# Node MLP regrouped into blocks that hold 64 partitions from each half of the nodes, with new piece scheduling and x-load timing

A Trainium2 kernel in Tile, reviewed for correctness before it was run.

## The reference

~~~python
import numpy as np
import jax
import jax.numpy as jnp
def _softmax(x, axis=-1):
    return jax.nn.softmax(x, axis=axis)
def _gelu(x):
    return jax.nn.gelu(x, approximate=True)
def _silu(x):
    return jax.nn.silu(x)
def _sigmoid(x):
    return jax.nn.sigmoid(x)
def _layernorm(x, axis=-1, eps=1e-05):
    m = jnp.mean(x, axis=axis, keepdims=True)
    v = jnp.var(x, axis=axis, keepdims=True)
    return (x - m) / jnp.sqrt(v + eps)
def _scatter_add(tgt, idx, src, axis=0):
    return tgt.at[idx].add(src)
def _segment_sum(src, seg, n):
    return jax.ops.segment_sum(src, seg, n)
kernel_name = 'mk_gnn_preln_d1_gnn_r8_08bc4e'
def setup_inputs(seed: int=0):
    np.random.seed(seed)
    _w = jnp.asarray
    def _rec_inputs():
        import jax
        import jax.numpy as jnp
        _gk = jax.random.key(seed)
        x = -0.0003713 + 1 * jax.random.normal(jax.random.fold_in(_gk, 1), (12500, 128), jnp.float32)
        _s = jax.random.randint(jax.random.fold_in(_gk, 2), (200000,), 0, 12500, jnp.int32)
        _d = jax.random.randint(jax.random.fold_in(_gk, 3), (200000,), 0, 12500, jnp.int32)
        _loop = jnp.arange(12500, dtype=jnp.int32)
        src = jnp.concatenate([_s, _d, _loop])
        dst = jnp.concatenate([_d, _s, _loop])
        _o = jnp.argsort(dst, stable=True)
        src = src[_o]
        dst = dst[_o]
        edge_attr_48 = -4.21973e-05 + 0.999841 * jax.random.normal(jax.random.fold_in(_gk, 12), (412500, 48), jnp.float32)
        return (x, src, dst, edge_attr_48)
    x, src, dst, edge_attr_48 = _rec_inputs()
    def _L0_gnn_setup():
        import jax, jax.numpy as jnp
        import numpy as np
        N_NODES = 12500
        N_EDGES = 200000
        NODE_DIM = 128
        EDGE_DIM = 48
        GLOBAL_DIM = 64
        N_GRAPHS = 64
        HIDDEN = 256
        key = jax.random.key(seed)
        ks = jax.random.split(key, 9)
        nodes = jax.random.normal(ks[0], (N_NODES, NODE_DIM), dtype=jnp.float32)
        edges = jax.random.normal(ks[1], (N_EDGES, EDGE_DIM), dtype=jnp.float32)
        edge_index = jax.random.randint(ks[2], (2, N_EDGES), 0, N_NODES, dtype=jnp.int64)
        batch = jnp.sort(jax.random.randint(ks[3], (N_NODES,), 0, N_GRAPHS, dtype=jnp.int64))
        graph_globals = jax.random.normal(ks[4], (N_GRAPHS, GLOBAL_DIM), dtype=jnp.float32)
        in_dim = NODE_DIM + EDGE_DIM + GLOBAL_DIM
        s1 = 1.0 / np.sqrt(in_dim)
        s2 = 1.0 / np.sqrt(HIDDEN)
        W1 = jax.random.uniform(ks[5], (in_dim, HIDDEN), minval=-s1, maxval=s1, dtype=jnp.float32)
        b1 = jax.random.uniform(ks[6], (HIDDEN,), minval=-s1, maxval=s1, dtype=jnp.float32)
        W2 = jax.random.uniform(ks[7], (HIDDEN, NODE_DIM), minval=-s2, maxval=s2, dtype=jnp.float32)
        b2 = jax.random.uniform(ks[8], (NODE_DIM,), minval=-s2, maxval=s2, dtype=jnp.float32)
        return {'nodes': nodes, 'edges': edges, 'edge_index': edge_index, 'batch': batch, 'graph_globals': graph_globals, 'W1': W1, 'b1': b1, 'W2': W2, 'b2': b2}
    _L0_gnn_all = _L0_gnn_setup()
    _L0_gnn_in = {k: v for k, v in _L0_gnn_all.items() if k in ('graph_globals', 'W1', 'b1', 'W2', 'b2')}
    del _L0_gnn_all
    return {'x': x, 'src': src, 'dst': dst, 'edge_attr_48': edge_attr_48, 'L0_gnn_graph_globals': _L0_gnn_in['graph_globals'], 'L0_gnn_W1': _L0_gnn_in['W1'], 'L0_gnn_b1': _L0_gnn_in['b1'], 'L0_gnn_W2': _L0_gnn_in['W2'], 'L0_gnn_b2': _L0_gnn_in['b2']}
def reference(x, src, dst, edge_attr_48, L0_gnn_graph_globals, L0_gnn_W1, L0_gnn_b1, L0_gnn_W2, L0_gnn_b2):
    import jax
    import jax.numpy as jnp
    def _L0_gnn_ref(nodes, edges, edge_index, batch, graph_globals, W1, b1, W2, b2):
        import jax, jax.numpy as jnp
        import numpy as np
        N_NODES = 12500
        N_EDGES = 200000
        NODE_DIM = 128
        EDGE_DIM = 48
        GLOBAL_DIM = 64
        N_GRAPHS = 64
        HIDDEN = 256
        recv = edge_index[1]
        agg = jax.ops.segment_sum(edges, recv, num_segments=N_NODES)
        u = graph_globals[batch]
        x = jnp.concatenate([nodes, agg, u], axis=1)
        h = jax.nn.relu(x @ W1 + b1)
        return h @ W2 + b2
    edge_index = jnp.stack([src, dst])
    batch0 = jnp.zeros((12500,), jnp.int32)
    h = jnp.maximum(_layernorm(x, axis=-1), 0.0)
    x = x + _L0_gnn_ref(h, edge_attr_48, edge_index, batch0, L0_gnn_graph_globals, L0_gnn_W1, L0_gnn_b1, L0_gnn_W2, L0_gnn_b2)
    return x
_drawn_inputs = setup_inputs
def setup_inputs(seed=0):
    import zlib
    import numpy as np
    out = dict(_drawn_inputs(seed))
    spreads = {}
    factors = {'L0_gnn_b1': 4.149}
    for name, (base, spread) in spreads.items():
        noise = np.random.default_rng([zlib.crc32(name.encode()), seed]).standard_normal(out[name].shape)
        drawn = base * np.exp(spread * noise) if base else spread * noise
        out[name] = jnp.asarray(drawn.astype(out[name].dtype))
    for name, factor in factors.items():
        out[name] = (out[name] * factor).astype(out[name].dtype)
    return out
~~~

## The kernel before

This version passed the check below.

~~~python
from contextlib import ExitStack
import concourse.bass as bass
import concourse.tile as tile
from concourse import mybir
from concourse.bass import ds
from concourse.masks import make_identity
from concourse._compat import with_exitstack
F32 = mybir.dt.float32
I32 = mybir.dt.int32
AF = mybir.ActivationFunctionType
OP = mybir.AluOpType
AX = mybir.AxisListType
DVE = mybir.EngineType.DVE
P = 128
EPS = 1e-5
@with_exitstack
def kernel_body(
    ctx: ExitStack,
    tc: tile.TileContext,
    x: bass.AP,
    dst: bass.AP,
    edge_attr: bass.AP,
    graph_globals: bass.AP,
    W1: bass.AP,
    b1: bass.AP,
    W2: bass.AP,
    b2: bass.AP,
    out: bass.AP,
):
    nc = tc.nc
    N, D = x.shape
    E, DE = edge_attr.shape
    G = graph_globals.shape[1]
    H = W1.shape[1]
    T = 8
    CE = P * T
    CG = 6
    GE = CG * CE
    SLIM, WIDE = 37, 44
    OFF = [-100, -69, 1 - SLIM, 0, 25, 57]
    WID = [WIDE, WIDE, SLIM, SLIM, WIDE, WIDE]
    PAD = -OFF[0]
    WG = OFF[-1] - OFF[0] + WID[-1]
    WA = 64
    HI = 64
    K2 = HI + DE
    NCH = -(-E // CE)
    NFULL = E // CE
    TAIL = E - NFULL * CE
    C0 = [0, NCH // 2, NCH]
    NI = -(-(C0[2] - C0[1]) // CG)
    NG = 2 * NI
    begins = [0, 2] + list(range(8, NI, 9)) + [NI]
    NB = len(begins) - 1
    IB = max(b - a for a, b in zip(begins, begins[1:]))
    assert -(-C0[1] // CG) == NI
    GB = P // CG * CG
    NH = H // P
    R = 4
    BN = R * P
    XBUFS = 4
    CL = 2
    PF = 15
    GSTEP = N * GE / E
    LEAST = int(GSTEP / 2) - 40
    sizes = [R] * (N // BN // 2 - 1) + [2, 2]
    NP = len(sizes)
    MID = sum(sizes) * P
    NM = N - 2 * MID
    END = MID + NM
    assert NM % R == 0 and NM < BN
    blocks = []
    for k, r in enumerate(sizes):
        a = sum(sizes[:k]) * P
        blocks += [(a, P, r), (END + a, P, r)]
    blocks.append((MID, NM // R, R))
    pairs = [[2 * k, 2 * k + 1] for k in range(NP)] + [[2 * NP]]
    shift = [PAD, -MID]
    LOW = [0, MID - OFF[0]]
    chunks = [min(CG, C0[s + 1] - C0[s] - i * CG) for s in range(2) for i in range(NI)]
    HIGH = [END - OFF[n - 1] - WID[n - 1] for n in chunks[:NI]] + [N - 1] * NI
    assert LOW[1] + OFF[0] + shift[1] == 0
    NC = max(max(h - LOW[g // NI] for g, h in enumerate(HIGH)) + WG, END + PAD + WA)
    BEGIN = [N * C0[s] * CE / E for s in range(2)]
    ready = [min(NI - 1, max(
        int(-(-(blocks[j][0] + blocks[j][2] * P + PAD + 1 - LEAST - BEGIN[s]) // GSTEP)) - 1
        for s, j in enumerate(pairs[k]))) for k in range(NP)]
    ctx.enter_context(tc.manual_schedule())
    const = ctx.enter_context(tc.tile_pool(name="const", bufs=1))
    big = ctx.enter_context(tc.tile_pool(name="big", bufs=1))
    psum = ctx.enter_context(tc.tile_pool(name="ps_agg", bufs=1, space=bass.MemoryType.PSUM))
    pst = ctx.enter_context(tc.tile_pool(name="ps_t", bufs=1, space=bass.MemoryType.PSUM))
    psh = ctx.enter_context(tc.tile_pool(name="ps_h", bufs=3, space=bass.MemoryType.PSUM))
    pso = ctx.enter_context(tc.tile_pool(name="ps_o", bufs=2, space=bass.MemoryType.PSUM))
    dp = ctx.enter_context(tc.tile_pool(name="dst", bufs=1))
    xp = ctx.enter_context(tc.tile_pool(name="x", bufs=XBUFS))
    sp = ctx.enter_context(tc.tile_pool(name="stats", bufs=1))
    mp = ctx.enter_context(tc.tile_pool(name="mlp", bufs=2))
    edge_ctx = ExitStack()
    ep = edge_ctx.enter_context(tc.tile_pool(name="edges", bufs=PF))
    ohp = edge_ctx.enter_context(tc.tile_pool(name="oh", bufs=2))
    aggT = big.tile([P, NC], F32)
    brow = const.tile([1, NB, 2 * IB * CG], F32)
    lo_i = const.tile([1, NG], I32)
    lo_f = const.tile([1, NG], F32)
    far_lo = const.tile([1, NG], F32)
    span = const.tile([P, NB, 2], F32)
    base = const.tile([P, NB, 2], F32)
    bad = const.tile([1, 1], I32)
    def load_edges(e, c0, n):
        f = min(n, NFULL - c0)
        if f:
            nc.sync.dma_start(
                e[:, :f], edge_attr[c0 * CE:(c0 + f) * CE].rearrange("(c p t) d -> p c (t d)", p=P, t=T))
        if f < n:
            last = TAIL // T
            nc.gpsimd.memset(e[:, f], 0.0)
            nc.sync.dma_start(
                e[:last, f], edge_attr[NFULL * CE:NFULL * CE + last * T].rearrange("(p t) d -> p (t d)", t=T))
            if TAIL % T:
                nc.sync.dma_start(
                    e[last:last + 1, f, :(TAIL % T) * DE],
                    edge_attr[None, NFULL * CE + last * T:E].rearrange("a t d -> a (t d)"))
    edges, hots, rels = {}, {}, {}
    e_loads = sorted(
        (c - C0[s], s, c, min(1 if s and c == C0[1] else CL, C0[s + 1] - c))
        for s in range(2) for c in C0[1:1 + s] + list(range(C0[s] + s, C0[s + 1], CL)))
    def next_edges():
        if e_loads:
            _, s, c, n = e_loads.pop(0)
            e = ep.tile([P, CL, T * DE], F32, name="e")
            load_edges(e, c, n)
            for k in range(n):
                edges[c + k] = (e[:, k], k == n - 1)
    def load_chunks(di, at, c, n, queue):
        full = max(0, min(n, NFULL - c))
        queue.dma_start(di[at:at + full], dst[c * CE:(c + full) * CE].rearrange("(c e) -> c e", e=CE))
        if full < n:
            for q in range(0, CE, TAIL):
                m = min(TAIL, CE - q)
                queue.dma_start(di[at + full:at + n, q:q + m], dst[None, E - m:E])
    def rows_of_block(b):
        return [sum(chunks[s * NI + begins[b]:s * NI + begins[b + 1]]) for s in range(2)]
    rows_in = [sum(rows_of_block(b)) for b in range(NB)]
    def load_dst(b, queue):
        di = dp.tile([P, CE], I32, name="di", bufs=2)
        at = 0
        for s, n in enumerate(rows_of_block(b)):
            load_chunks(di, at, C0[s] + begins[b] * CG, n, queue)
            at += n
        return di
    def rows_of(ap, a, m, r):
        return ap[a:a + m * r].rearrange("(p r) d -> p (r d)", p=m)
    xs, xts, xns, xbs, hTs, hids, pos = {}, {}, {}, {}, {}, {}, {}
    x_loads = []
    def load_x(k):
        if k >= len(pairs):
            return
        xt = xp.tile([P, 2, R * D], F32, name="xt")
        xts[k] = xt
        def load(i, j):
            a, m, r = blocks[j]
            f = m - m % 16
            nc.gpsimd.dma_start(xt[:f, i, :r * D], rows_of(x, a, f, r))
            if f < m:
                nc.gpsimd.dma_start(xt[f:m, i, :r * D], rows_of(x, a + f * r, m - f, r))
        for i, j in enumerate(pairs[k]):
            xs[j] = xt[:, i].rearrange("p (r d) -> p r d", d=D)
            x_loads.append((k, lambda i=i, j=j: load(i, j), step))
    came = {}
    def next_x(late=0):
        if x_loads and x_loads[0][2] <= step - late:
            k, load, _ = x_loads.pop(0)
            load()
            came[k] = step
    first = const.tile([1, NG], I32)
    first0 = const.tile([1, 2, begins[1]], I32)
    w1h = const.tile([D, H], F32)
    w1a = const.tile([P, H], F32)
    w1u = const.tile([G, H], F32)
    w2 = const.tile([P, NH, D], F32)
    b1_sb = const.tile([P, NH], F32)
    u = const.tile([G, 1], F32)
    b2_sb = const.tile([P, D], F32)
    bias = const.tile([P, NH], F32)
    with nc.allow_non_contiguous_dma(reason="a few hundred numbers, once"):
        begin = begins[1]
        nc.sync.dma_start(
            first0, dst[:2 * C0[1] * CE].rearrange("(a s e) -> a s e", a=1, s=2)[:, :, GE // 2:begin * GE:GE])
    dis = {0: load_dst(0, nc.scalar)}
    for i in range(PF):
        next_edges()
        if i == 1:
            dis[1] = load_dst(1, nc.sync)
    zero = const.tile([P, 1], F32)
    nc.gpsimd.memset(zero, 0.0)
    eps = const.tile([P, 1], F32)
    nc.gpsimd.memset(eps, EPS)
    offs = const.tile([1, CG], F32)
    cols = const.tile([1, 2 * IB, CG], F32)
    for k in range(CG):
        nc.gpsimd.memset(offs[:, k:k + 1], float(-OFF[k]))
        nc.gpsimd.memset(cols[:, :, k:k + 1], float(1 - WID[k]))
    cols = cols.rearrange("a i k -> a (i k)")
    one = const.tile([1, 1], F32)
    nc.gpsimd.memset(one, 1.0)
    ident = const.tile([P, P], F32)
    make_identity(nc, ident)
    iota = const.tile([P, WIDE], F32)
    nc.gpsimd.iota(iota, pattern=[[1, WIDE]], base=0, channel_multiplier=0,
                   allow_small_or_imprecise_dtypes=True)
    with nc.allow_non_contiguous_dma(reason="a few hundred numbers, once"):
        for s in range(2):
            mid0 = C0[s] * CE
            n = min(NI, (E - mid0) // GE)
            nc.gpsimd.dma_start(
                first[:, s * NI:s * NI + n],
                dst[mid0:mid0 + n * GE].rearrange("(a g e) -> a g e", a=1, e=GE)[:, :, GE // 2])
            for i in range(n, NI):
                m = mid0 + i * GE + GE // 2
                assert m < E
                nc.gpsimd.dma_start(first[:, s * NI + i:s * NI + i + 1], dst[None, m:m + 1])
    low = const.tile([1, NG], F32)
    high = const.tile([1, NG], F32)
    for s in range(2):
        nc.gpsimd.memset(low[:, s * NI:(s + 1) * NI], float(LOW[s]))
        nc.gpsimd.memset(high[:, s * NI:(s + 1) * NI], float(HIGH[s * NI]))
        if HIGH[(s + 1) * NI - 1] != HIGH[s * NI]:
            nc.gpsimd.memset(high[:, (s + 1) * NI - 1:(s + 1) * NI], float(HIGH[(s + 1) * NI - 1]))
    last_cols = const.tile([1, 2 * IB * CG], F32)
    at = 0
    for n in rows_of_block(NB - 1):
        nc.gpsimd.tensor_copy(last_cols[:, at:at + n], cols[:, :n])
        at += n
    for c in range(0, 2048, 1024):
        nc.gpsimd.memset(aggT[:, c:c + 1024], 0.0)
    step = -4
    for k in range(XBUFS):
        load_x(k)
    next_x()
    next_x()
    nc.gpsimd.memset(w1a, 0.0)
    with nc.allow_non_contiguous_dma(reason="a few hundred numbers, once"):
        nc.gpsimd.dma_start(w1h, W1[0:D])
        nc.gpsimd.dma_start(w1u, W1[D + DE:D + DE + G])
        nc.gpsimd.dma_start(u, graph_globals[0:1].rearrange("a g -> g a"))
        nc.gpsimd.dma_start(b1_sb, b1.rearrange("(a p) -> p a", p=P))
        nc.gpsimd.dma_start(w1a[0:DE], W1[D:D + DE])
        nc.gpsimd.dma_start(w1a[HI:K2], W1[D:D + DE])
        nc.gpsimd.dma_start(w2, W2.rearrange("(a p) d -> p a d", p=P))
        nc.gpsimd.dma_start(b2_sb, b2[None, :].to_broadcast([P, D]))
    for c in range(2048, NC, 1024):
        nc.gpsimd.memset(aggT[:, c:min(c + 1024, NC)], 0.0)
    least = const.tile([1, NG], F32)
    nc.gpsimd.iota(least, pattern=[[0, 2], [1, NI]], base=0, channel_multiplier=0,
                   allow_small_or_imprecise_dtypes=True)
    nc.gpsimd.memset(span, 0.0)
    warm = const.tile([P, 1], F32)
    nc.scalar.activation(warm, eps, AF.Sqrt, bias=eps)
    acc = []
    for i in range(2):
        ps = psum.tile([P, 512], F32, name=f"ps{i}")
        nc.vector.memset(ps, 0.0)
        acc.append(ps)
    spare = pso.tile([P, R, D], F32, name="po")
    def stir(n):
        for _ in range(n):
            nc.tensor.matmul(spare[:, 0], ident, ident, start=True, stop=True)
    Q = 4 * T
    def hot(i, s, k, t):
        c = ((k % 2) * 2 + s) * T + t
        if k // 2 == 1:
            return hots[i][:, c * SLIM:(c + 1) * SLIM]
        at = Q * SLIM + (k // 4 * Q + c) * WIDE
        return hots[i][:, at:at + WIDE]
    def onehot(i, pairs_of, half=None):
        if i >= NI:
            return
        if i not in hots:
            hots[i] = ohp.tile([P, Q * (SLIM + 2 * WIDE)], F32, name="oh")
        b = max(b for b in range(NB) if begins[b] <= i)
        r = rels[b][:, i - begins[b]]
        pairs_of = [h for h in pairs_of if 2 * h < max(chunks[i], chunks[NI + i])]
        if not pairs_of:
            return
        n = len(pairs_of)
        w = SLIM if pairs_of[0] == 1 else WIDE
        at = 0 if pairs_of[0] == 1 else Q * (SLIM + pairs_of[0] // 2 * WIDE)
        q = slice(0, Q) if half is None else slice(half * Q // 2, (half + 1) * Q // 2)
        m = q.stop - q.start
        nc.vector.tensor_tensor(
            hots[i][:, at:at + n * Q * w].rearrange("p (h q w) -> p h q w", h=n, w=w)[:, :, q],
            iota[:, None, None, :w].to_broadcast([P, n, m, w]),
            r[:, pairs_of[0]:pairs_of[-1] + 1:2, q][:, :, :, None].to_broadcast([P, n, m, w]), OP.is_equal)
    def contract(i, k):
        ps = acc[i % len(acc)]
        o = OFF[k] - OFF[0]
        groups = [(s, s * NI + i, C0[s] + i * CG + k) for s in range(2) if k < chunks[s * NI + i]]
        for t in range(T):
            for s, g, c in groups:
                nc.tensor.matmul(
                    ps[s * HI:s * HI + DE, o:o + WID[k]], edges[c][0][:, t * DE:(t + 1) * DE],
                    hot(i, s, k, t), start=(k == 0 and t == 0),
                    stop=(k == chunks[g] - 1 and t == T - 1), skip_group_check=True)
        for s, g, c in groups:
            if edges.pop(c)[1]:
                next_edges()
    def add(s, i):
        g = s * NI + i
        wg = OFF[chunks[g] - 1] - OFF[0] + WID[chunks[g] - 1]
        _, at = nc.values_load_multi_w_load_instructions(
            lo_i[0:1, g:g + 1], engines=[DVE], min_val=0, max_val=HIGH[g] - LOW[s],
            skip_runtime_bounds_check_because="clamped on the chip")
        h = slice(s * HI, s * HI + DE)
        to = aggT[h, ds(at[0], wg)]
        nc.vector.tensor_tensor(to, to, acc[i % len(acc)][h, :wg], OP.add)
    def first_nodes(b):
        at = 0
        for s, n in enumerate(rows_of_block(b)):
            g = s * NI + begins[b]
            m = -(-n // CG)
            nc.vector.tensor_tensor(
                brow[:, b, at:at + m * CG].rearrange("a (i k) -> a i k", k=CG),
                offs[:, None, :].to_broadcast([1, m, CG]),
                (first[:, g:g + m] if b else first0[:, s])[:, :, None].to_broadcast([1, m, CG]), OP.subtract)
            at += n
    def first_columns():
        nc.vector.tensor_tensor(lo_f, first, low, OP.max)
        nc.vector.tensor_tensor(lo_f, lo_f, high, OP.min)
        nc.vector.tensor_tensor(lo_i, lo_f, low, OP.subtract)
        nc.vector.tensor_tensor(far_lo, first, lo_f, OP.subtract)
        nc.vector.tensor_tensor(far_lo, far_lo, far_lo, OP.mult)
    def shift_dst(b, di):
        rows = rows_in[b]
        ra, rb = rows_of_block(b)
        pb = pst.tile([P, 2], F32, name="pt")
        nc.tensor.matmul(pb[:rows, 0:1], brow[:, b, :rows], one, start=True, stop=True)
        nc.tensor.matmul(pb[:rows, 1:2], (cols if b < NB - 1 else last_cols)[:, :rows], one, start=True, stop=True)
        nc.scalar.copy(base[:rows, b], pb[:rows])
        df = dp.tile([P, CE], F32, name="df", bufs=2)
        nc.scalar.activation(df[:rows], di[:rows], AF.Identity, bias=base[:rows, b, 0:1])
        return df
    def spread(b, df, parts=(0, 1), start=False):
        ra, rb = rows_of_block(b)
        if 0 in parts:
            rels[b] = dp.tile([P, IB, CG // 2, 4 * T], F32, name="rel", bufs=2)
            if b == NB - 1:
                nc.gpsimd.memset(rels[b][:, NI - 1 - begins[b]], 0.0)
        rv = rels[b].rearrange("p i h (k s t) -> p s t (i h k)", s=2, t=T)
        q = T // 2
        for t0 in [a * q for a in parts]:
            own = start and t0
            pt = turn_dst(df, ra + rb, t0, *((psh, "ph") if own else (pst, "pt")))
            nc.scalar.copy(rv[:, 0, t0:t0 + q, :ra], pt[:, :, :ra])
            (nc.vector.tensor_copy if start else nc.scalar.copy)(rv[:, 1, t0:t0 + q, :rb], pt[:, :, ra:ra + rb])
    def turn_dst(df, rows, t0, pool, name):
        dv = df.rearrange("c (p t) -> c t p", t=T)
        pt = pool.tile([P, T // 2, P], F32, name=name)
        for t in range(T // 2):
            nc.tensor.transpose(pt[:, t, :rows], dv[:rows, t0 + t, :], ident[:rows, :rows])
        return pt[:, :, :rows]
    def check_dst(b, df):
        rows = rows_in[b]
        for s, sign in ((0, -1.0), (1, 1.0)):
            far = dp.tile([P, CE], F32, name="far")
            nc.scalar.activation(far[:rows], df[:rows], AF.Relu, bias=(zero, base[:, b, 1:2])[s][:rows], scale=sign,
                                 accum_out=span[:rows, b, s:s + 1])
    def decide():
        wcol = const.tile([P, 1], F32)
        wrow = const.tile([1, P + 2 * NG], F32)
        wmax = const.tile([1, 1], F32)
        for s in range(2):
            h = least[:, s * NI:(s + 1) * NI]
            nc.vector.tensor_scalar(h, h, GSTEP, BEGIN[s] + LEAST, OP.mult, OP.add)
        nc.vector.tensor_tensor(wrow[:, P:P + NG], least, first, OP.subtract)
        nc.vector.tensor_copy(wrow[:, P + NG:], far_lo)
        nc.vector.tensor_reduce(wcol, span.rearrange("p b s -> p (b s)"), AX.X, OP.max)
        pw = pst.tile([1, P], F32, name="pt")
        nc.tensor.transpose(pw, wcol, ident)
        nc.vector.tensor_copy(wrow[:, :P], pw)
        nc.vector.tensor_reduce(wmax, wrow, AX.X, OP.max)
        nc.vector.tensor_scalar(bad, wmax, 0.0, 1.0, OP.max, OP.min)
    def first_bias():
        pb = pst.tile([P, NH], F32, name="pt")
        for a in range(NH):
            nc.tensor.matmul(pb[:, a:a + 1], w1u[:, a * P:(a + 1) * P], u, start=True, stop=True)
        nc.vector.tensor_tensor(bias, pb, b1_sb, OP.add)
    parts = []
    def normalization(k):
        js = pairs[k]
        _, m, nr = blocks[js[0]]
        q = len(js) * nr
        st = sp.tile([P, 2 * R, 6], F32, name="st", bufs=2)
        sc = sp.tile([P, 2 * R], F32, name="sc", bufs=2)
        sh = sp.tile([P, 2 * R], F32, name="sh", bufs=2)
        su = sp.tile([P, 2 * R], F32, name="su")
        def variance():
            me, qe, mo, qo = [st[:m, :q, i] for i in (1, 2, 4, 5)]
            di = sp.tile([P, 2 * R], F32, name="df2")
            va = sp.tile([P, 2 * R], F32, name="va")
            nc.vector.tensor_tensor(di[:m, :q], me, mo, OP.subtract)
            nc.vector.tensor_tensor(va[:m, :q], qe, qo, OP.add)
            nc.vector.tensor_tensor(su[:m, :q], me, mo, OP.add)
            nc.vector.tensor_tensor(di[:m, :q], di[:m, :q], di[:m, :q], OP.mult)
            nc.vector.scalar_tensor_tensor(va[:m, :q], di[:m, :q], D / 4.0, va[:m, :q], OP.mult, OP.add)
            nc.scalar.activation(sc[:m, :q], va[:m, :q], AF.Sqrt, bias=eps[:m], scale=1.0 / D)
        def finish():
            nc.vector.reciprocal(sc[:m, :q], sc[:m, :q])
            nc.vector.scalar_tensor_tensor(sh[:m, :q], su[:m, :q], -0.5, sc[:m, :q], OP.mult, OP.mult)
        def row(i, j, r):
            if r == 0:
                xns[j] = mp.tile([P, R, D], F32, name="xn")
            c = i * nr + r
            nc.scalar.activation(xns[j][:m, r], xs[j][:m, r], AF.Relu, bias=sh[:m, c:c + 1], scale=sc[:m, c:c + 1])
        for i, j in enumerate(js):
            for r in range(nr):
                parts.append((k, None, lambda i=i, j=j, r=r: nc.vector.bn_stats(st[:m, i * nr + r, :], xs[j][:m, r, :])))
        parts.append((k, None, variance))
        parts.append((k, None, finish))
        for i, j in enumerate(js):
            for r in range(nr):
                parts.append((k, j, lambda i=i, j=j, r=r: row(i, j, r)))
    def transpose(j):
        _, m, nr = blocks[j]
        pt = pst.tile([P, R, P], F32, name="pt")
        xn = xns.pop(j)
        for r in range(nr):
            nc.tensor.transpose(pt[:, r, :m], xn[:m, r], ident[:m, :m])
        hT = mp.tile([P, BN], F32, name="hT", bufs=4)
        hTs[j] = hT[:, :m * nr]
        nc.scalar.copy(hTs[j].rearrange("d (p r) -> d p r", r=nr), pt[:, :nr, :m].rearrange("d r p -> d p r"))
    phs = {}
    def hidden_x(k, a, j):
        _, m, nr = blocks[j]
        if a == 0:
            hids[j] = mp.tile([P, NH, R, P], F32, name="hid", bufs=4)
            js = pairs[k]
            if j == js[0]:
                n = len(js)
                xb = mp.tile([P, 2, R, D], F32, name="xb", bufs=2)
                nc.vector.tensor_tensor(xb[:m, :n, :nr], xts[k].rearrange("p i (r d) -> p i r d", d=D)[:m, :n, :nr],
                                        b2_sb[:m, None, None, :].to_broadcast([m, n, nr, D]), OP.add)
                for n, q in enumerate(js):
                    xbs[q] = xb[:, n]
        phs[j, a] = psh.tile([P, BN], F32, name="ph")
        for c in (0, HI):
            nc.tensor.matmul(phs[j, a][c:c + HI, :nr * m], w1h[:, a * P + c:a * P + c + HI], hTs[j],
                             start=True, stop=False, skip_group_check=True)
    def hidden_sums(k, a):
        js = pairs[k]
        if len(js) == 2:
            for s, j in enumerate(js):
                at = blocks[j][0] + shift[s]
                n = blocks[j][2] * P
                h = slice(s * HI, s * HI + DE)
                for c in (0, HI):
                    nc.tensor.matmul(phs[j, a][c:c + HI, :n], w1a[h, a * P + c:a * P + c + HI], aggT[h, at:at + n],
                                     start=False, stop=True, skip_group_check=True)
        else:
            for c in (0, HI):
                nc.tensor.matmul(phs[js[0], a][c:c + HI, :NM], w1a[:K2, a * P + c:a * P + c + HI], mid[:K2],
                                 start=False, stop=True, skip_group_check=True)
        for j in js:
            _, m, nr = blocks[j]
            nc.scalar.activation(hids[j][:, a, :nr, :m], phs.pop((j, a))[:, :nr * m].rearrange("h (p r) -> h r p", r=nr),
                                 AF.Relu, bias=bias[:, a:a + 1])
    def output(j, r):
        _, m, nr = blocks[j]
        if r == 0:
            pos[j] = pso.tile([P, R, D], F32, name="po")
        for a in range(NH):
            for c in range(0, m, HI):
                k = min(m, c + HI)
                nc.tensor.matmul(pos[j][c:k, r], hids[j][:, a, r, c:k], w2[:, a], start=(a == 0), stop=(a == NH - 1),
                                 skip_group_check=True)
        if r == nr - 1:
            late.append(j)
    def store(j):
        a0, m, nr = blocks[j]
        ot = mp.tile([P, R, D], F32, name="ot")
        nc.vector.tensor_tensor(ot[:m, :nr], pos.pop(j)[:m, :nr], xbs.pop(j)[:m, :nr], OP.add)
        k = m - m % 16
        od = ot[:, :nr].rearrange("p r d -> p (r d)")
        nc.sync.dma_start(rows_of(out, a0, k, nr), od[:k])
        if k < m:
            nc.sync.dma_start(rows_of(out, a0 + k * nr, m - k, nr), od[k:m])
    mid = big.tile([P, NM], F32)
    def copy_middle(s):
        at = MID + shift[s]
        h = slice(s * HI, s * HI + DE if s else HI)
        nc.scalar.copy(mid[h], aggT[h, at:at + NM])
    order = [j for js in pairs for j in js]
    early = [(at, 0.9, lambda j=j: turn(j)) for at, j in zip((11, 13, 20, 22), order)]
    pieces = early[:2]
    for k, js in enumerate(pairs):
        at = CG * ((ready + [NI - 1])[k] + 1) + 2
        nxt = pairs[k + 2] if k + 2 < len(pairs) else []
        if len(js) == 1:
            pieces.append((at, 0.0, lambda: copy_middle(0)))
        us = 0.9 * blocks[js[0]][2] / R
        parts_of = [(at - (8 if k else 12), us, lambda k=k, a=a, j=j: hidden_x(k, a, j)) for a in range(NH) for j in js]
        sums = [(at, us, lambda k=k, a=a: hidden_sums(k, a)) for a in range(NH)]
        m = len(js)
        pieces += parts_of[:m + 1] + (early[2:] if k == 0 else []) + sums[:1] + parts_of[m + 1:] + sums[1:]
        for s in range(2):
            if s < len(nxt):
                pieces.append((at, 0.9 * blocks[nxt[s]][2] / R, lambda j=nxt[s]: turn(j)))
            if s < len(js):
                for r in range(blocks[js[s]][2]):
                    pieces.append((at, 0.45, lambda j=js[s], r=r: output(j, r)))
    late = []
    begun = 0
    turned = -1
    freed = 0
    def next_part(force=False):
        nonlocal begun
        if not parts and begun < len(pairs) and (force or (
                begun in came and not any(q == begun for q, _, _ in x_loads) and came[begun] <= step - 8)):
            while x_loads and x_loads[0][0] <= begun:
                next_x()
            normalization(begun)
            begun += 1
        if parts and (force or parts[0][1] is None or turned >= pairs[max(parts[0][0] - 1, 0)][-1]
                      or parts[0][0] == 0):
            parts.pop(0)[2]()
    def normalized(j):
        return begun > j // 2 and all(q is None or q > j for _, q, _ in parts) and not (
            parts and parts[0][0] <= j // 2 and parts[0][1] is None)
    def turn(j):
        nonlocal turned
        while not normalized(j):
            next_part(True)
        transpose(j)
        turned = j
    def pop_piece():
        nonlocal freed
        pieces.pop(0)[2]()
        if freed < len(pairs) and xbs and max(xbs) >= pairs[freed][-1]:
            load_x(freed + XBUFS)
            freed += 1
    def store_late():
        while late:
            store(late.pop(0))
    stir(4)
    first_nodes(0)
    dfs = {0: shift_dst(0, dis[0])}
    stir(5)
    spread(0, dfs[0], start=True)
    stir(3)
    for h in range(3):
        for half in range(2):
            onehot(0, (h,), half)
    first_nodes(1)
    plan = {}
    def at_step(i, k, f):
        plan.setdefault(CG * i + k, []).append(f)
    def do_shift(b):
        dfs[b] = shift_dst(b, dis[b])
    def do_load(b):
        dis[b] = load_dst(b, nc.sync)
    for b in range(1, NB):
        i = begins[b]
        if b > 1:
            at_step(max(begins[b - 1], i - 7), 4, lambda b=b: do_load(b))
        at_step(max(0, i - 3), 2, lambda b=b: do_shift(b))
        at_step(max(0, i - 2), 4, lambda b=b: spread(b, dfs[b], (0,)))
        at_step(i - 1, 0, lambda b=b: spread(b, dfs[b], (1,)))
    for b in range(NB):
        at_step(begins[b] + (3 if b else 1), 5, lambda b=b: check_dst(b, dfs[b]))
    at_step(0, 3, first_columns)
    at_step(0, 5, lambda: [first_nodes(b) for b in range(2, NB)])
    at_step(1, 3, first_bias)
    at_step(2, 0, lambda: nc.gpsimd.memset(mid, 0.0))
    at_step(NI - 6, 0, lambda: copy_middle(1))
    at_step(NI - 1, 3, decide)
    credit = 0.0
    for step in range(CG * NI + 3):
        i, k = divmod(step, CG)
        if i < NI:
            contract(i, k)
        for f in plan.get(step, []):
            f()
        if step % 3 == 2:
            next_x(1)
        if k == 0:
            if i > 0:
                add(0, i - 1)
                add(1, i - 1)
        if k == 0:
            hots.pop(i - 1, None)
            onehot(i + 1, (0, 2))
        if k == 2:
            onehot(i + 1, (1,))
        store_late()
        for _ in range(2 if step % 2 or step < 20 else 1):
            next_part()
        credit = min(credit + 0.72, 1.2)
        n = len(pieces)
        while pieces and pieces[0][0] <= step and pieces[0][1] <= credit:
            credit -= pieces[0][1]
            pop_piece()
        if n == len(pieces) and step < 26:
            stir(1)
    while pieces:
        pop_piece()
        store_late()
    edge_ctx.close()
    isbad = nc.values_load(bad[0:1, 0:1], min_val=0, max_val=1,
                           skip_runtime_bounds_check_because="clamped to 0..1 on the chip")
    with tc.If(isbad >= 1):
        with tc.tile_pool(name="any", bufs=1) as ap:
            lo_row = ap.tile([1, P], I32, name="lo_row")
            hi_row = ap.tile([1, P], I32, name="hi_row")
            iota_a = ap.tile([P, WA], F32, name="iota_a")
            nc.gpsimd.iota(iota_a, pattern=[[1, WA]], base=0, channel_multiplier=0,
                           allow_small_or_imprecise_dtypes=True)
            nc.gpsimd.memset(aggT, 0.0)
            def windows(s, e_view, r_view, c):
                low_s, high_s = (0, END - 1) if s == 0 else (END, N - 1)
                lo, hi = [nc.values_load(row[0:1, c], min_val=low_s, max_val=high_s,
                                         skip_runtime_bounds_check_because="clamped on the chip")
                          for row in (lo_row, hi_row)]
                r = ap.tile([P, T], F32, name="r")
                nc.vector.tensor_scalar(r, r_view, float(WA), None, OP.add)
                with tc.For_i(lo, hi + 1, WA) as at:
                    at = nc.s_assert_within(at, low_s, high_s, skip_runtime_bounds_check_because="at most hi")
                    nc.vector.tensor_scalar(r, r, float(-WA), None, OP.add)
                    oh = ap.tile([P, T, WA], F32, name="oh2")
                    nc.vector.tensor_tensor(oh, iota_a[:, None, :].to_broadcast([P, T, WA]),
                                            r[:, :, None].to_broadcast([P, T, WA]), OP.is_equal)
                    h = slice(s * HI, s * HI + DE)
                    ps = acc[0][h, :WA]
                    for t in range(T):
                        nc.tensor.matmul(ps, e_view[:, t * DE:(t + 1) * DE], oh[:, t, :],
                                         start=(t == 0), stop=(t == T - 1))
                    to = aggT[h, ds(at + shift[s], WA)]
                    nc.vector.tensor_tensor(to, to, ps, OP.add)
            for s, (low_s, high_s) in enumerate(((0, END - 1), (END, N - 1))):
                for c0 in range(0, NCH, GB):
                    rows = min(GB, NCH - c0)
                    di = dp.tile([P, CE], I32, name="di", bufs=2)
                    load_chunks(di, 0, c0, rows, nc.sync)
                    df = dp.tile([P, CE], F32, name="df", bufs=2)
                    nc.vector.tensor_copy(df[:rows], di[:rows])
                    ends = ap.tile([P, 2], F32, name="ends")
                    nc.vector.tensor_reduce(ends[:rows, 0:1], df[:rows], AX.X, OP.min)
                    nc.vector.tensor_reduce(ends[:rows, 1:2], df[:rows], AX.X, OP.max)
                    nc.vector.tensor_scalar(ends[:rows], ends[:rows], float(low_s), float(high_s), OP.max, OP.min)
                    nc.vector.tensor_scalar(df[:rows], df[:rows], ends[:rows, 0:1], None, OP.subtract)
                    for q, row in ((0, lo_row), (1, hi_row)):
                        pr = pst.tile([1, P], F32, name="pt")
                        nc.tensor.transpose(pr[:, :rows], ends[:rows, q:q + 1], ident[:rows, :rows])
                        nc.vector.tensor_copy(row[:, :rows], pr[:, :rows])
                    rel = ap.tile([P, P, T], F32, name="rel")
                    for t0 in (0, T // 2):
                        nc.scalar.copy(rel[:, :rows, t0:t0 + T // 2].rearrange("p c t -> p t c"),
                                       turn_dst(df, rows, t0, pst, "pt"))
                    full = min(rows, NFULL - c0)
                    with tc.For_i(0, full, 1) as c:
                        e = ap.tile([P, T * DE], F32, name="e2")
                        nc.sync.dma_start(
                            e, edge_attr[ds(c * CE + c0 * CE, CE)].rearrange("(p t) d -> p (t d)", t=T))
                        windows(s, e, rel[:, ds(c, 1), :].rearrange("p c t -> p (c t)"), ds(c, 1))
                    if full < rows:
                        e = ap.tile([P, 1, T * DE], F32, name="e3")
                        load_edges(e, NFULL, 1)
                        windows(s, e[:, 0], rel[:, full, :], slice(full, full + 1))
        for s in range(2):
            copy_middle(s)
        for k, js in enumerate(pairs):
            load_x(k)
            while x_loads:
                next_x()
            normalization(k)
            while parts:
                parts.pop(0)[2]()
            for j in js:
                transpose(j)
            for a in range(NH):
                for j in js:
                    hidden_x(k, a, j)
                hidden_sums(k, a)
            for j in js:
                for r in range(blocks[j][2]):
                    output(j, r)
                store_late()
_INS = ["x", "dst", "edge_attr_48", "L0_gnn_graph_globals", "L0_gnn_W1", "L0_gnn_b1", "L0_gnn_W2", "L0_gnn_b2"]
_OUTS = [((12500, 128), "float32")]
def kernel(**inputs):
    import numpy as _np
    import concourse.bacc as _bacc
    import concourse.tile as _tile
    from concourse import mybir as _mybir
    from concourse.bass_utils import run_bass_kernel_spmd as _run
    nc = _bacc.Bacc("TRN2", target_bir_lowering=False, num_devices=1)
    arrays, args = {}, []
    for name in _INS:
        a = _np.ascontiguousarray(inputs[name])
        arrays[f"in_{name}_dram"] = a
        args.append(nc.dram_tensor(f"in_{name}_dram", a.shape, _mybir.dt.from_np(a.dtype), kind="ExternalInput").ap())
    for i, (shape, dtype) in enumerate(_OUTS):
        dt = _mybir.dt.from_np(_np.dtype(dtype))
        args.append(nc.dram_tensor(f"out_{i}_dram", shape, dt, kind="ExternalOutput").ap())
    with _tile.TileContext(nc) as tc:
        kernel_body(tc, *args)
    r = _run(nc, [arrays], core_ids=[0])
    got = tuple(r.results[0][f"out_{i}_dram"] for i in range(len(_OUTS)))
    return got[0]
~~~

## The change

Each MLP block now carries rows from both ends of the node range: partitions 0–63 hold first-half nodes and partitions 64–127 hold the matching nodes after `END`. A single block can therefore be finished as soon as both halves of `aggT` reach it, and the blocks become ready one at a time instead of in pairs. The aggregate matmuls alternate the two row halves between the two hidden PSUM banks through `a = s ^ q`. The work list is rebuilt per block, x loads are paced by step number, and the last small store moves to the scalar queue.

~~~diff
--- before.py
+++ after.py
@@ -58,34 +58,33 @@
     NH = H // P
     R = 4
     BN = R * P
     XBUFS = 4
+    PH = P // 2
     CL = 2
     PF = 15
     GSTEP = N * GE / E
     LEAST = int(GSTEP / 2) - 40
-    sizes = [R] * (N // BN // 2 - 1) + [2, 2]
-    NP = len(sizes)
-    MID = sum(sizes) * P
+    sizes = [2] + [R] * (N // BN - 1) + [2]
+    NB2 = len(sizes)
+    MID = sum(sizes) * PH
     NM = N - 2 * MID
     END = MID + NM
     assert NM % R == 0 and NM < BN
-    blocks = []
-    for k, r in enumerate(sizes):
-        a = sum(sizes[:k]) * P
-        blocks += [(a, P, r), (END + a, P, r)]
-    blocks.append((MID, NM // R, R))
-    pairs = [[2 * k, 2 * k + 1] for k in range(NP)] + [[2 * NP]]
+    blocks = [(sum(sizes[:j]) * PH, P, r) for j, r in enumerate(sizes)] + [(MID, NM // R, R)]
+    pairs = [[0]] + [list(range(j, min(j + 2, NB2 - 1))) for j in range(1, NB2 - 1, 2)] + [[NB2 - 1], [NB2]]
+    assert sorted(sum(pairs, [])) == list(range(NB2 + 1))
+    pair_of = {j: k for k, js in enumerate(pairs) for j in js}
     shift = [PAD, -MID]
     LOW = [0, MID - OFF[0]]
     chunks = [min(CG, C0[s + 1] - C0[s] - i * CG) for s in range(2) for i in range(NI)]
     HIGH = [END - OFF[n - 1] - WID[n - 1] for n in chunks[:NI]] + [N - 1] * NI
     assert LOW[1] + OFF[0] + shift[1] == 0
     NC = max(max(h - LOW[g // NI] for g, h in enumerate(HIGH)) + WG, END + PAD + WA)
     BEGIN = [N * C0[s] * CE / E for s in range(2)]
     ready = [min(NI - 1, max(
-        int(-(-(blocks[j][0] + blocks[j][2] * P + PAD + 1 - LEAST - BEGIN[s]) // GSTEP)) - 1
-        for s, j in enumerate(pairs[k]))) for k in range(NP)]
+        int(-(-(s * END + blocks[j][0] + blocks[j][2] * PH + PAD + 1 - LEAST - BEGIN[s]) // GSTEP)) - 1
+        for s in range(2))) for j in range(NB2)] + [NI - 1]
     ctx.enter_context(tc.manual_schedule())
     const = ctx.enter_context(tc.tile_pool(name="const", bufs=1))
     big = ctx.enter_context(tc.tile_pool(name="big", bufs=1))
     psum = ctx.enter_context(tc.tile_pool(name="ps_agg", bufs=1, space=bass.MemoryType.PSUM))
@@ -159,15 +158,19 @@
         xt = xp.tile([P, 2, R * D], F32, name="xt")
         xts[k] = xt
         def load(i, j):
             a, m, r = blocks[j]
+            if j < NB2:
+                for s in range(2):
+                    nc.gpsimd.dma_start(xt[s * PH:(s + 1) * PH, i, :r * D], rows_of(x, s * END + a, PH, r))
+                return
             f = m - m % 16
             nc.gpsimd.dma_start(xt[:f, i, :r * D], rows_of(x, a, f, r))
             if f < m:
                 nc.gpsimd.dma_start(xt[f:m, i, :r * D], rows_of(x, a + f * r, m - f, r))
         for i, j in enumerate(pairs[k]):
             xs[j] = xt[:, i].rearrange("p (r d) -> p r d", d=D)
-            x_loads.append((k, lambda i=i, j=j: load(i, j), step))
+            x_loads.append((k, lambda i=i, j=j: load(i, j), max(step, 16 * (k - 2) + 6)))
     came = {}
     def next_x(late=0):
         if x_loads and x_loads[0][2] <= step - late:
             k, load, _ = x_loads.pop(0)
@@ -237,19 +240,20 @@
     step = -4
     for k in range(XBUFS):
         load_x(k)
     next_x()
-    next_x()
     nc.gpsimd.memset(w1a, 0.0)
     with nc.allow_non_contiguous_dma(reason="a few hundred numbers, once"):
         nc.gpsimd.dma_start(w1h, W1[0:D])
+        next_x()
         nc.gpsimd.dma_start(w1u, W1[D + DE:D + DE + G])
         nc.gpsimd.dma_start(u, graph_globals[0:1].rearrange("a g -> g a"))
         nc.gpsimd.dma_start(b1_sb, b1.rearrange("(a p) -> p a", p=P))
         nc.gpsimd.dma_start(w1a[0:DE], W1[D:D + DE])
         nc.gpsimd.dma_start(w1a[HI:K2], W1[D:D + DE])
         nc.gpsimd.dma_start(w2, W2.rearrange("(a p) d -> p a d", p=P))
         nc.gpsimd.dma_start(b2_sb, b2[None, :].to_broadcast([P, D]))
+    next_x()
     for c in range(2048, NC, 1024):
         nc.gpsimd.memset(aggT[:, c:min(c + 1024, NC)], 0.0)
     least = const.tile([1, NG], F32)
     nc.gpsimd.iota(least, pattern=[[0, 2], [1, NI]], base=0, channel_multiplier=0,
@@ -429,12 +433,13 @@
         hT = mp.tile([P, BN], F32, name="hT", bufs=4)
         hTs[j] = hT[:, :m * nr]
         nc.scalar.copy(hTs[j].rearrange("d (p r) -> d p r", r=nr), pt[:, :nr, :m].rearrange("d r p -> d p r"))
     phs = {}
-    def hidden_x(k, a, j):
+    def hidden_x(j, a):
         _, m, nr = blocks[j]
         if a == 0:
             hids[j] = mp.tile([P, NH, R, P], F32, name="hid", bufs=4)
+            k = pair_of[j]
             js = pairs[k]
             if j == js[0]:
                 n = len(js)
                 xb = mp.tile([P, 2, R, D], F32, name="xb", bufs=2)
@@ -445,24 +450,24 @@
         phs[j, a] = psh.tile([P, BN], F32, name="ph")
         for c in (0, HI):
             nc.tensor.matmul(phs[j, a][c:c + HI, :nr * m], w1h[:, a * P + c:a * P + c + HI], hTs[j],
                              start=True, stop=False, skip_group_check=True)
-    def hidden_sums(k, a):
-        js = pairs[k]
-        if len(js) == 2:
-            for s, j in enumerate(js):
-                at = blocks[j][0] + shift[s]
-                n = blocks[j][2] * P
+    def hidden_sums(j, q):
+        at, m, nr = blocks[j]
+        n = nr * PH
+        if j < NB2:
+            for s in range(2):
+                a = s ^ q
                 h = slice(s * HI, s * HI + DE)
+                f = s * END + at + shift[s]
                 for c in (0, HI):
-                    nc.tensor.matmul(phs[j, a][c:c + HI, :n], w1a[h, a * P + c:a * P + c + HI], aggT[h, at:at + n],
-                                     start=False, stop=True, skip_group_check=True)
+                    nc.tensor.matmul(phs[j, a][c:c + HI, s * n:(s + 1) * n], w1a[h, a * P + c:a * P + c + HI],
+                                     aggT[h, f:f + n], start=False, stop=True, skip_group_check=True)
         else:
             for c in (0, HI):
-                nc.tensor.matmul(phs[js[0], a][c:c + HI, :NM], w1a[:K2, a * P + c:a * P + c + HI], mid[:K2],
+                nc.tensor.matmul(phs[j, q][c:c + HI, :NM], w1a[:K2, q * P + c:q * P + c + HI], mid[:K2],
                                  start=False, stop=True, skip_group_check=True)
-        for j in js:
-            _, m, nr = blocks[j]
+        for a in [[], [0, 1]][q] if j < NB2 else [q]:
             nc.scalar.activation(hids[j][:, a, :nr, :m], phs.pop((j, a))[:, :nr * m].rearrange("h (p r) -> h r p", r=nr),
                                  AF.Relu, bias=bias[:, a:a + 1])
     def output(j, r):
         _, m, nr = blocks[j]
@@ -480,35 +485,40 @@
         ot = mp.tile([P, R, D], F32, name="ot")
         nc.vector.tensor_tensor(ot[:m, :nr], pos.pop(j)[:m, :nr], xbs.pop(j)[:m, :nr], OP.add)
         k = m - m % 16
         od = ot[:, :nr].rearrange("p r d -> p (r d)")
+        if j < NB2:
+            for s in range(2):
+                nc.sync.dma_start(rows_of(out, s * END + a0, PH, nr), od[s * PH:(s + 1) * PH])
+            return
         nc.sync.dma_start(rows_of(out, a0, k, nr), od[:k])
         if k < m:
-            nc.sync.dma_start(rows_of(out, a0 + k * nr, m - k, nr), od[k:m])
+            nc.scalar.dma_start(rows_of(out, a0 + k * nr, m - k, nr), od[k:m])
     mid = big.tile([P, NM], F32)
     def copy_middle(s):
         at = MID + shift[s]
         h = slice(s * HI, s * HI + DE if s else HI)
         nc.scalar.copy(mid[h], aggT[h, at:at + NM])
-    order = [j for js in pairs for j in js]
-    early = [(at, 0.9, lambda j=j: turn(j)) for at, j in zip((11, 13, 20, 22), order)]
-    pieces = early[:2]
-    for k, js in enumerate(pairs):
-        at = CG * ((ready + [NI - 1])[k] + 1) + 2
-        nxt = pairs[k + 2] if k + 2 < len(pairs) else []
-        if len(js) == 1:
-            pieces.append((at, 0.0, lambda: copy_middle(0)))
-        us = 0.9 * blocks[js[0]][2] / R
-        parts_of = [(at - (8 if k else 12), us, lambda k=k, a=a, j=j: hidden_x(k, a, j)) for a in range(NH) for j in js]
-        sums = [(at, us, lambda k=k, a=a: hidden_sums(k, a)) for a in range(NH)]
-        m = len(js)
-        pieces += parts_of[:m + 1] + (early[2:] if k == 0 else []) + sums[:1] + parts_of[m + 1:] + sums[1:]
-        for s in range(2):
-            if s < len(nxt):
-                pieces.append((at, 0.9 * blocks[nxt[s]][2] / R, lambda j=nxt[s]: turn(j)))
-            if s < len(js):
-                for r in range(blocks[js[s]][2]):
-                    pieces.append((at, 0.45, lambda j=js[s], r=r: output(j, r)))
+    at = [CG * (g + 1) + 2 for g in ready]
+    size = [blocks[j][2] / R if j < NB2 else NM / BN for j in range(NB2 + 1)]
+    def piece_x(j, a):
+        pieces.append((at[j] - 8, 0.9 * size[j], lambda: hidden_x(j, a)))
+    pieces = [(8, 0.4, lambda: turn(0)), (12, 0.8, lambda: turn(1))]
+    piece_x(0, 0)
+    piece_x(0, 1)
+    for j in range(NB2 + 1):
+        if j == NB2:
+            pieces.append((at[j], 0.0, lambda: copy_middle(0)))
+        for q in range(2):
+            pieces.append((at[j], 0.6 * size[j], lambda j=j, q=q: hidden_sums(j, q)))
+        if j + 2 <= NB2:
+            pieces.append((at[j], 0.8 * size[j + 2], lambda j=j: turn(j + 2)))
+        if j < NB2:
+            piece_x(j + 1, 0)
+        for r in range(blocks[j][2]):
+            pieces.append((at[j], 0.45, lambda j=j, r=r: output(j, r)))
+        if j < NB2:
+            piece_x(j + 1, 1)
     late = []
     begun = 0
     turned = -1
     freed = 0
@@ -519,14 +529,13 @@
             while x_loads and x_loads[0][0] <= begun:
                 next_x()
             normalization(begun)
             begun += 1
-        if parts and (force or parts[0][1] is None or turned >= pairs[max(parts[0][0] - 1, 0)][-1]
-                      or parts[0][0] == 0):
+        if parts and (force or parts[0][1] is None or turned >= parts[0][1] - 2):
             parts.pop(0)[2]()
     def normalized(j):
-        return begun > j // 2 and all(q is None or q > j for _, q, _ in parts) and not (
-            parts and parts[0][0] <= j // 2 and parts[0][1] is None)
+        return begun > pair_of[j] and all(q is None or q > j for _, q, _ in parts) and not (
+            parts and parts[0][0] <= pair_of[j] and parts[0][1] is None)
     def turn(j):
         nonlocal turned
         while not normalized(j):
             next_part(True)
@@ -534,9 +543,9 @@
         turned = j
     def pop_piece():
         nonlocal freed
         pieces.pop(0)[2]()
-        if freed < len(pairs) and xbs and max(xbs) >= pairs[freed][-1]:
+        if freed < len(pairs) and xbs and max(xbs) >= pairs[freed][-1] and turned >= pairs[freed][-1]:
             load_x(freed + XBUFS)
             freed += 1
     def store_late():
         while late:
@@ -593,14 +602,14 @@
             onehot(i + 1, (1,))
         store_late()
         for _ in range(2 if step % 2 or step < 20 else 1):
             next_part()
-        credit = min(credit + 0.72, 1.2)
+        credit = min(credit + 0.75, 1.2)
         n = len(pieces)
         while pieces and pieces[0][0] <= step and pieces[0][1] <= credit:
             credit -= pieces[0][1]
             pop_piece()
-        if n == len(pieces) and step < 26:
+        if n == len(pieces) and step < 14:
             stir(1)
     while pieces:
         pop_piece()
         store_late()
@@ -675,13 +684,13 @@
             while parts:
                 parts.pop(0)[2]()
             for j in js:
                 transpose(j)
-            for a in range(NH):
-                for j in js:
-                    hidden_x(k, a, j)
-                hidden_sums(k, a)
             for j in js:
+                for a in range(NH):
+                    hidden_x(j, a)
+                for q in range(2):
+                    hidden_sums(j, q)
                 for r in range(blocks[j][2]):
                     output(j, r)
                 store_late()
 _INS = ["x", "dst", "edge_attr_48", "L0_gnn_graph_globals", "L0_gnn_W1", "L0_gnn_b1", "L0_gnn_W2", "L0_gnn_b2"]
~~~

## The check

The check is the build for the chip, then a run in the instruction-level simulator with its race detector on. The run must end, and the outputs must be finite and agree with the reference within bounds. The ways it can end:

A. it passes
B. a data race: two accesses to the same memory (SBUF, PSUM or DRAM) that nothing orders, a PSUM bank conflict among them
C. a semaphore race: a wait that different increments can meet, or an increment or clear that is not ordered with a wait and can change what the wait sees
D. deadlock or hang: instructions wait on each other for ever, whether the build finds the cycle, the simulator stops, or the run times out
E. NaN or inf turns up in an output or on the way
F. wrong values: finite, but they differ from the reference by more than the check allows
G. a read of memory that was never written or still holds another tile's data, or an access out of bounds
H. the build refuses the kernel: no space, an operand or instruction that the hardware rules do not allow, or a check of the builder such as low-precision accumulation
I. the chip stops the program with an error

## The review, before the run

**Layout.** `sizes = [2] + [4]*23 + [2]` sums to 96. This gives MID = 6144, NM = 212, END = 6356 and NB2 = 25, so MID, NM and END keep their old values. The 15 pairs are `[0]`, `[1,2]`…`[21,22]`, `[23]`, `[24]`, `[25]`, and blocks within a pair share `m` and `nr`.

`transpose` puts row p, r at column `p*nr+r`. Columns 0..n-1 are then first-half nodes and n..2n-1 second-half nodes, with n = 64·nr. `hidden_sums` reads `f = s*END + at + shift[s]`, which is at+100 or at+212 and matches how `add` places nodes. Loads and stores use the same `s*END + a`. Together with block 25 (48·4 + 5·4 = 212 rows) they cover `out` exactly once.

**Aggregate readiness.** `ready` needs group i+1's window start to lie past the block in both halves, and s=1 dominates. `at` is 14, 20, 32, 38, … 194, 206, 206, 206. The adds of group i come at step 6(i+1), two steps earlier. The final adds at step 204 precede every piece marked 206.

**x loads, the tempting trap.** `while x_loads and x_loads[0][0] <= begun: next_x()` would spin for ever at build if a forced load carried a due step later than `step`. Due steps are 16(k-2)+6. Pair 2 is due at 6 and first forced at 20. Pair 3 is due at 22 against 38, pair 4 at 38 against 56, pair 8 at 102 against 122, pair 12 at 166 against 188, pair 13 at 182 against 194, and pair 14 at 198 against 206. The fallback runs with `step` = 206, at or above every due step. `load_x(k)` is always called well before its forced `turn`.

**Slots in program order.**
- `xt` (4): `load_x(freed + XBUFS)` follows the rows and the `xb` add of pair `freed`. The added `turned` test covers the rows. At `hidden_x(j+1,0)`, `turn(j+2)` is already done, so `freed` never stalls.
- `xn` (2): `turned >= parts[0][1] - 2` is exactly the slot rule. Forced rows of j come after `turn(j-1)`.
- `ph` (3): `hidden_x(j+1,0)` follows both activations of block j, so two are live.
- `hT` and `hid` (4) are safe by at least one block.
- `xb` and `po` (2): for every reuse inside the step loop, more than 1.2 credit of pieces lies between the last `output` and the reuse, so `store_late` runs first. The final loop stores after every piece.
- `spare` shares `po`. Stirring ends at step 13, and block 1's output, which takes that slot, starts at step 20 or later.

**PSUM bits.** `hidden_x` starts the bank over all `nr*m` columns. The four accumulations per bank write disjoint column/partition pieces, none with `start`. An early `stop` does not clear written-bits (the Trainium skill, "PSUM — Partial Sum Buffer"), and the group check is skipped. Both banks exist before `hidden_sums(j,0)`, and activation waits for q = 1.

**Least trusted place.** In `hidden_sums`, q=0 sends the s=1 row tile into bank 1, then q=1 sends the s=0 row tile into bank 1. The same PSUM page forbids simultaneous writes from different row tiles to one bank × quadrant. The XOR separates neighbouring row halves, yet the q boundary stays close: the same quadrant recurs two matmuls later. Columns are disjoint and TensorE issues in order, so an address or semaphore race detector should see one ordered engine.

**Other checks.**
- Single-block pairs read only `[:m, :n, :nr]`, so the unwritten half of `xt` is untouched.
- `mid` is cleared at step 12, long before its copies.
- `bias` is ready at step 9, before the first hidden activation at step 14 or later.
- No removed name (`NP`, `order`) is still used, and `for a in [[], [0, 1]][q] if … else [q]` parses as intended.
- SBUF sizes are unchanged, and PSUM still uses 2+1+3+2 = 8 banks.
- The scalar-queue store reads `ot` through normal Tile ordering.
- The arithmetic is unchanged.

Chances: A 79%, B 7%, C 1%, D 4%, E 1%, F 4%, G 1%, H 2%, I 1%.
Forecast: A.

## The result

The version failed with a data race.

~~~text
PsumBankConflict: PSUM bank conflict (core 0): PE WRITE(ph_669) and the earlier PE WRITE(ph_669) both use PSUM bank 4, partitions 0-31, and nothing orders them: the earlier instruction is PE instruction #298 and engine PE is only synchronized with PE instructions through #238. PSUM collision: two Tensor Engine matmuls from different row tiles (stationary operands at SBUF partitions 64 and 0, tiling mode 64x64) write the same PSUM bank quadrant (partitions 0-63 and 0-63) without ordering. The PE array runs different row tiles of one tiling mode concurrently; on trn2 this is NRT error 1004 (PSUM_COLLISION) at 4 or more fp32 columns per matmul and silently wrong sums at 1-2 columns. Order the two with a semaphore wait, or put them on different banks. (neuron-cc's scheduler fences such pairs, in a pass concourse does not run; Tile serializes the accesses to each PSUM bank.)
Prior Instruction I-695 :  PE Matmult wait:S[DVE_49]>=58 out=[dt.float32@ph_669_set+128:[[512, 64], [1, 128]]] in=[dt.float32@aggT_93_set+419796:[[6556, 48], [1, 128]], dt.float32@w1a_104_set+16512:[[256, 48], [1, 64]]] start_tensor_calc=False stop_tensor_calc=True tile_size=(64, 64) tile_position=(64, 0) 
Current Instruction I-697 :  PE Matmult out=[dt.float32@ph_669_set:[[512, 64], [1, 128]]] in=[dt.float32@aggT_93_set+100:[[6556, 48], [1, 128]], dt.float32@w1a_104_set+128:[[256, 48], [1, 64]]] start_tensor_calc=False stop_tensor_calc=True tile_size=(64, 64) tile_position=(0, 0) 
~~~

## The repair

A later version passed the same check. Against the failing version:

~~~diff
--- before.py
+++ after.py
@@ -466,8 +466,9 @@
             for c in (0, HI):
                 nc.tensor.matmul(phs[j, q][c:c + HI, :NM], w1a[:K2, q * P + c:q * P + c + HI], mid[:K2],
                                  start=False, stop=True, skip_group_check=True)
-        for a in [[], [0, 1]][q] if j < NB2 else [q]:
-            nc.scalar.activation(hids[j][:, a, :nr, :m], phs.pop((j, a))[:, :nr * m].rearrange("h (p r) -> h r p", r=nr),
+        for a, h, f in ((q, 0, PH), (1 - q, PH, P)) if j < NB2 else ((q, 0, m),):
+            nc.scalar.activation(hids[j][:, a, :nr, h:f],
+                                 phs[j, a][:, h * nr:f * nr].rearrange("h (p r) -> h r p", r=nr),
                                  AF.Relu, bias=bias[:, a:a + 1])
     def output(j, r):
         _, m, nr = blocks[j]
~~~

## Why

The fault is in `hidden_sums(j, q)` of the failing version. For each q it loops over s, sets `a = s ^ q`, and accumulates into `phs[j, a]`. The stationary operand is `w1a[h, ...]` with `h = slice(s * HI, s * HI + DE)`, so s=0 uses the PE row tile at partition 0 and s=1 the one at partition 64.

For one block the order on TensorE is:

1. q=0, s=0 into bank 0, c=0 then c=64.
2. q=0, s=1 into bank 1, c=0 then c=64.
3. q=1, s=0 into bank 1, c=0 then c=64.
4. q=1, s=1 into bank 0, c=0 then c=64.

Here "bank 0" and "bank 1" mean the tiles `phs[j, 0]` and `phs[j, 1]`. The XOR keeps neighbouring row halves apart inside one q. Across the q boundary, bank 1 gets row tile 64 and then row tile 0.

No activation stands between q=0 and q=1. `for a in [[], [0, 1]][q] if j < NB2 else [q]` gives an empty list for q=0, so both banks are read only after q=1.

The operands in the message match this. I-695 reads `w1a` at 16512 = 64·256 + 128, which is row 64 with a=1 and c=0. It reads `aggT` at 419796 = 64·6556 + 212, which is s=1 with `at` = 0, so this is block 0. It writes columns 128 to 255 of `ph_669`.

I-697 reads `w1a` at 128 (row 0, a=1, c=0) and `aggT` at 100 (s=0). It writes columns 0 to 127 of the same tile. Both write partitions 0–63 in 64x64 mode. The pair is therefore step 2, c=0 against step 3, c=0, two matmuls apart.

The columns are disjoint, but the rule goes by bank and quadrant. Issue order on one engine does not keep different row tiles from running together. The message says that PE is synchronized with its own instructions only through #238, while the earlier write is #298.

The kernel before did not meet this. In the old `hidden_sums(k, a)`, s=0 went to one block's bank and s=1 to another's, so each `ph` tile took aggregate matmuls from one row tile only. Stacking both halves of the nodes into one block brought both row tiles into each `ph` tile.

The repair changes only the activation loop. After q=0 it reads `(0, 0, PH)` and `(1, PH, P)`, exactly the two halves that q=0 has just completed. After q=1 it reads `(1, 0, PH)` and `(0, PH, P)`.

Each half receives `hidden_x` and then one aggregate accumulation, so reading it after its own q is numerically complete. ScalarE waits for the q=0 matmuls. The q=1 matmuls into the same bank wait for that read, because Tile tracks PSUM dependencies per bank and not per column. That puts a semaphore chain from TensorE to ScalarE and back between the two row tiles, in both banks. It cures the fault rather than silencing the check.

Replacing `phs.pop((j, a))` by `phs[j, a]` only follows from reading each bank twice. The middle block's `((q, 0, m),)` behaves as before. `a = s ^ q` stays and is still needed to separate s=0 from s=1 inside one q.

The repaired version passes with the rest of the change intact. So the layout, the x-load pacing, the slot rules and the scalar-queue store did not cause this result.

The evidence does not settle whether the bank 0 pair (step 1 against step 4) would have been reported next. It has the same form, but no run shown reports it.

## On a chip

It would do harm on a chip when the two matmuls overlap in time. The Trainium skill's page "PSUM — Partial Sum Buffer" reports as measured that TensorE writes from different row tiles of one tiling mode into one bank × quadrant raise error 1004 at four or more fp32 columns, and these matmuls write 128. Nothing shown ran this kernel on a chip.

## The review in hindsight

The review named the cause and chose another letter. Under "Least trusted place" it listed the right lines and cited the row-tile rule. It also counted the distance correctly: "the same quadrant recurs two matmuls later". I-695 and I-697 are that pair.

The step that went wrong is the dismissal: "Columns are disjoint and TensorE issues in order, so an address or semaphore race detector should see one ordered engine." Neither reason answers the rule just cited. That rule goes by bank and quadrant, so disjoint columns do not help. It exists because row tiles of the same engine run concurrently, so issue order does not help either. The review also assumed, without support, that the detector treats TensorE as fully ordered against itself, although the answer list counts a PSUM bank conflict as a race.

Writing out the eight matmuls of one block as (row tile, bank, quadrant) and looking for a semaphore between two row tiles in one bank would have settled it. `[[], [0, 1]][q]` places no reader between q=0 and q=1, so no read of the bank supplies one, and I-697 is printed with no wait.

Nothing shown contradicts the review's findings on layout, slots and x-load pacing: the repaired version passes with that code unchanged.

## What to carry to other kernels

When matmuls use stationary operands at different start partitions, list each one as (tiling mode, row tile, PSUM bank, quadrant) and require a semaphore chain or an explicit drain between different row tiles of one tiling mode that share a bank and quadrant. Program order on TensorE and disjoint columns are not such a chain. In the repair here, a ScalarE read of each bank between the two groups supplied one under Tile; check that the later group does wait for such a read. Look for this whenever a regrouping packs data from two partition halves into one accumulator tile.
